# A change to a kernel

A Trainium2 kernel in raw Bass. Each change is traced through the code before it is run; then its result is given, and at the end why.

## The inputs

From the reference program:

~~~python
kernel_name = 'mk_prb_d1_jaxref_r8_a6d265'
~~~

The reference program's inputs, by name, type and shape:

~~~text
L0_attn_x: float32 [16, 256, 128]
L0_attn_Wq: float32 [128, 128]
L0_attn_bq: float32 [128]
L0_attn_Wl: float32 [128, 32]
L0_attn_bl: float32 [32]
L0_attn_Wk: float32 [32, 128]
L0_attn_bk: float32 [128]
L0_attn_Wv: float32 [32, 128]
L0_attn_bv: float32 [128]
L0_attn_Wo: float32 [128, 128]
L0_attn_bo: float32 [128]
L0_ffn_Wq: float32 [128, 256]
L0_ffn_bq: float32 [256]
L0_ffn_bn_gamma: float32 [32]
L0_ffn_bn_beta: float32 [32]
L0_ffn_sub_key0: float32 [32, 16]
L0_ffn_sub_key1: float32 [32, 16]
L0_ffn_expert_down: float32 [128, 128]
L0_ffn_expert_up: float32 [128, 128]
~~~

## The kernel

This version passes the check below. Parts that the changes do not touch are left out, as marked.

~~~python
from contextlib import ExitStack
import numpy as np
import concourse.bass as bass
from concourse import mybir
F32 = mybir.dt.float32
BF16 = mybir.dt.bfloat16
ALU = mybir.AluOpType
ACT = mybir.ActivationFunctionType
AX = mybir.AxisListType.X
P = 128
NEG = -1.0e20
C_ID, C_AVG, C_GRP = 0, 128, 256
C_ONE = C_GRP + 248
C_END = C_ONE + 32
def constants():
    c = np.zeros((P, C_END), np.float32)
    p = np.arange(P)
    c[p, C_ID + p] = 1.0
    c[:, C_AVG:C_AVG + P] = (p[:, None] % 32 == p[None, :] % 32) / 8.0
    c[p, C_GRP + 120 + p // 16] = 1.0
    c[:, C_ONE:C_END] = np.array([0x3F803F80], np.uint32).view(np.float32)
    return c
def program(nc, x, Wq, bq, Wl, bl, Wk, bk, Wv, bv, Wo, bo,
            fWq, fbq, gamma, beta, key0, key1, down, up, const, scratch, out):
    B, S, D = x.shape
    T = B * S
    NT = T // P
    CH = 512
    NC = T // CH
    TC = CH // P
    BT = S // P
    L = Wl.shape[1]
    H, DH = 16, 8
    NPAIR = H // 2
    SCALE = float(DH) ** -0.5
    VC = DH + 1
    VT = 2 * H * VC
    FH, FQ = 8, 32
    G = 2 * FH
    NK = 32
    TOP = 4
    KP = NK + TOP
    E = down.shape[0]
    TERMS = 6
    ROWS = TERMS * DH
    PARTS = 3
    RUNS = (((0, 0, 3), (3, 0, 1), (4, 0, 2)),
            ((0, 0, 2), (2, 0, 3), (5, 0, 1)))
    RING = 4
    LAG = 11
    LN_EPS, BN_EPS, NORM_EPS = 1e-5, 1e-5, 1e-12
# ... lines 52 to 54 left out
    with ctx:
        def sb(name, shape, dt=F32):
            return ctx.enter_context(nc.sbuf_tensor(name, shape, dt))
        def sem(name):
            return ctx.enter_context(nc.semaphore(name))
# ... lines 60 to 77 left out
        kblk = sb("kblk", [P, 8, NK])
        x_sb = sb("x_sb", [P, NT, D])
        xnT = sb("xnT", [P, T])
# ... lines 81 to 83 left out
        nm = ve
        eps = sb("eps", [P, 1])
# ... lines 86 to 89 left out
        fqT = sb("fqT", [P, 2, T])
        rn_t = sb("rn_t", [P, CH]); rn = sb("rn", [P, NT, G])
        QS = sb("QS", [P, RING, NPAIR, S], BF16)
        KS = sb("KS", [P, RING, NPAIR, S], BF16)
        negm = sb("negm", [P, 2, BT, 2, NPAIR])
        mpart = sb("mpart", [P, BT, 2, 2, NPAIR], BF16)
        mT = sb("mT", [2 * H, S], BF16)
        Eb = sb("Eb", [P, 4, 2 * BT * S])
        xn_sb = Eb[:, 0, :].rearrange("p (a t d) -> p a t d", a=2, t=TC)
        sq = [Eb[:, 1 - i, :].rearrange("p (r n) -> p r n", r=2) for i in range(2)]
        q32 = Eb[:, 2, :].rearrange("p (r n) -> p r n", r=2)
        r32 = Eb[:, 3, :].rearrange("p (r n) -> p r n", r=2)
        Osb = sb("Osb", [P, 2, S])
        rden = sb("rden", [P, BT * H]); on = sb("on", [P, BT, D]); onT = sb("onT", [P, S])
        ysb = sb("ysb", [P, 2, BT, D])
        NH = BT * FH
        s_sb = sb("s_sb", [P, NH, 2, KP]); r_sb = sb("r_sb", [P, NH, KP])
        top8 = sb("top8", [P, NH, 2, 8]); top4 = sb("top4", [P, NH, 8])
        ZW = NK + 3 * TOP
        z_sb = sb("z_sb", [P, NH, ZW])
        den = sb("den", [P, NH, 2]); dinv = sb("dinv", [P, NH, 2])
        cmp = sb("cmp", [P, NH, TOP, TOP]); cm2 = sb("cm2", [P, NH, TOP, 2])
        ties = sb("ties", [P, NH, 6]); rank = sb("rank", [P, 4, NH, TOP])
        p0 = sb("p0", [P, NH, TOP]); p0s = sb("p0s", [P, NH, 2]); p0r = sb("p0r", [P, 3, NH])
        dd = sb("dd", [P, NH]); a0 = sb("a0", [P, NH, TOP])
        prod = sb("prod", [P, BT, FH, TOP, NK])
        wgT = sb("wgT", [P, S])
        s_last = fqT[:, 0, 0:NH * 2 * KP].rearrange("p (h a k) -> p h a k", a=2, k=KP)
        wgT_last, onT_last = fqT[:, 1, 0:S], fqT[:, 1, S:2 * S]
        SI = [ctx.enter_context(nc.psum_tensor(f"SI{i}", [P, 1024], F32)) for i in range(2)]
        SJ = ctx.enter_context(nc.psum_tensor("SJ", [P, 1024], F32))
        bank = [ctx.enter_context(nc.psum_tensor(f"bank{i}", [P, 512], F32)) for i in range(2)]
        psO, psM = bank[0][:, :], bank[1][:, :]
        psX = [psO, SI[1][:, 512:1024]]
        def value_bank(c):
            return psV if c < NC - 1 else psX[0]
        psQ, psK, psV = SJ[:, 0:512], SJ[:, 512:1024], SI[1][:, 0:512]
        psW = psQ
        psF = [SI[0][:, 0:512], SI[0][:, 512:1024], psM]
        psN = [psO[:, 0:P], psM[:, 0:P], psO[:, 2 * P:3 * P], psO[:, 3 * P:4 * P]]
        psB = psM
        psG = [SJ[:, 0:512], SJ[:, 512:1024]]
        psS = [SI[0][:, 0:512], SI[0][:, 512:1024]]
        psT, psC, psP = SI[0][:, 0:S], SI[1][:, 0:512], SI[0][:, 512:512 + S]
        psY = SJ[:, :].rearrange("p (t z) -> p t z", t=2)[:, :, 0:D]
        FILTER = 2
        REPLACED = (0, 4, 10, 12, 16)
        names = (
            "w0 w w2 eps stats aggr std rstd nm xn xT xnT vzero vzero2 vone kone pad pad2 "
            "wl wl_ev wkv wkv_ev q q_ev k k_ev v v_ev f f_ev f_st "
            "hi_q hi_k r_q r_k mid_q mid_k lo_q lo_k spill0 spill1 "
            "kn1 kn2 kn3 kn4 kn5 krep kmm kblk dT downT "
            "ba bb bc bd bn dve_step "
            "ff sq n2 n2c n2r n2s rnT rn g g_ev "
            "si mx mh ms mt mt_ev mrow "
            "sj ex pv o_ev ct ct_ev rd on onp onT "
            "fs fs_ev t8 t4 mr z ze es fd fe "
            "cmp c2 tie rk sel p0 ps p1 p2 dd fa rest "
            "pr last_pr wt wt_ev wg y y_ev fin last_fin st0 st1 xb").split()
        s = {n: sem("s_" + n) for n in names}
        s_x = [sem(f"s_x{c}") for c in range(NC)]
        s_load = [sem(f"s_load{i}") for i in range(RING)]
        VSPLIT = 5
        def v_tiles(c0, c1):
            return vhat[:, VC + c0 * TC * VT:VC + c1 * TC * VT].rearrange("p (n v) -> p n v", v=2 * VC)
        block = ctx.enter_context(nc.Block())
        NSLOT = NPAIR * B
        N0 = NSLOT - LAG
        LB = B - 1
        def second(n):
            return SJ if n <= N0 else (SJ, SI[1], SI[0])[(n - N0) % 3]
        def col(v):
            return v.rearrange("(p a) -> p a", a=1)
        def four(v):
            return col(v).unsqueeze(0).to_broadcast([4, FQ, 1])
        W0LOADS = [(cst[:, :], const), (wl_sb[:, :], Wl), (wkv_in[:, 0, :], Wk), (wkv_in[:, 1, :], Wv),
                   (vecs[0:L, 6:7], col(bl))]
        WLOADS = [(fwq_sb[:, :], fWq), (wq_sb[:, :], Wq), (vecs[:, 0:1], col(bq)), (vecs[:, 1:2], col(bk)),
# ... lines 168 to 173 left out
        NSPILL = 2 * PARTS
        NLOAD = 2 * sum(len(runs) for runs in RUNS)
        @block.sync
        def _(sp):
            for c in range(NC):
                sp.dma_start(x_sb[:, TC * c:TC * (c + 1), :], xt[:, TC * c:TC * (c + 1), :]).then_inc(s_x[c], 16)
                if c == 0:
                    for dst, src in W0LOADS:
                        sp.dma_start(dst, src).then_inc(s["w0"], 16)
                if c == 1:
                    for dst, src in WLOADS:
                        sp.dma_start(dst, src).then_inc(s["w"], 16)
            for dst, src in W2LOADS:
                sp.dma_start(dst, src).then_inc(s["w2"], 16)
            for e in range(2):
                r0 = 64 * e + ROWS
                ones = KS[r0:r0 + 2, :, :, :].rearrange("p a r n -> p (a r n)").bitcast(F32)
                sp.dma_start(ones.rearrange("p (a n) -> p a n", n=32),
                             const[0:2, C_ONE:C_END].unsqueeze(1).to_broadcast([2, RING * NPAIR * S // 64, 32])).then_inc(s["kone"], 16)
            def spill(c):
                for part, nm in enumerate(("hi_", "mid_", "lo_")):
                    for t in range(2):
                        sp.wait_ge(s[nm + "qk"[t]], c + 1)
                        sp.dma_start(scratch[t, c, :, part],
                                     parts[:, c % 2, t, part, :]).then_inc(s[f"spill{c % 2}"], 16)
            def store(b):
                if b < LB - 1:
                    sp.wait_ge(s["fin"], b + 1)
                else:
                    sp.wait_ge(s["last_fin"], b - LB + 2)
                sp.dma_start(ot[:, BT * b:BT * (b + 1), :], ysb[:, b % 2, :, :]).then_inc(s[f"st{b % 2}"], 16)
            def load(b, e):
                c, o = b // 2, (b % 2) * S
                sp.wait_ge(s[f"spill{c % 2}"], 16 * NSPILL * (c // 2 + 1))
                if b >= RING:
                    sp.wait_ge(s["sj"], NPAIR * (b - RING + 1))
                for t, dst in ((0, QS[:, b % RING]), (1, KS[:, b % RING])):
                    for term, part, length in RUNS[t]:
                        r0 = 64 * e + DH * term
                        src = scratch[t, c, NPAIR * e:NPAIR * (e + 1), part:part + length].rearrange("r a d n -> (a d) r n")
                        sp.dma_start(dst[r0:r0 + DH * length], src[:, :, o:o + S]).then_inc(s_load[b % RING], 16)
            def max_rows(b):
                sp.wait_ge(s["mt_ev"], b + 1)
                for e in range(2):
                    r0 = 64 * e + ROWS
                    sp.dma_start(QS[r0:r0 + 2, b % RING, :, :], mT[H * e:H * (e + 1), :]).then_inc(s["mrow"], 16)
            for c in range(NC):
                spill(c)
                if 3 <= c < 7:
                    load((c - 3) // 2, (c - 3) % 2)
            for it in range(1, B + 4):
                if it <= B:
                    max_rows(it - 1)
                if it == 1:
                    load(2, 0)
                    load(2, 1)
                if it + 2 < B:
                    load(it + 2, 0)
                    load(it + 2, 1)
                if it >= 4:
                    store(it - 4)
            for e in range(2):
                sp.wait_ge(s[f"st{e}"], 16 * B // 2)
        @block.scalar
        def _(act):
            A = nc.scalar.activation
            def first_part(c, t):
                nm = "qk"[t]
                act.wait_ge(s[nm + "_ev"], c + 1)
                if c >= 2 and t == 0:
                    act.wait_ge(s[f"spill{c % 2}"], 16 * NSPILL * (c // 2))
                A(parts[:, c % 2, t, 0, :], q32[:, t, :], ACT.Copy).then_inc(s["hi_" + nm], 1)
            def second_part(c, t):
                nm = "qk"[t]
                act.wait_ge(s["r_" + nm], c + 1)
                A(parts[:, c % 2, t, 1, :], r32[:, t, :], ACT.Copy).then_inc(s["mid_" + nm], 1)
            def features(c, r):
                i = 2 * c + r
                act.wait_ge(s["f"], i + 1)
                A(fqT[:, r, c * CH:(c + 1) * CH], psF[i % 3], ACT.Identity, bias=vecs[:, 4 + r:5 + r]).then_inc(s["f_ev"], 1)
            def deviations(c):
                act.wait_ge(s["aggr"], c + 1)
                if c == 0:
                    act.wait_ge(s["eps"], 1)
                A(sd[:, TC * c:TC * (c + 1)], mv[:, TC * c:TC * (c + 1), 1], ACT.Sqrt, bias=eps[:, :]).then_inc(s["std"], 1)
            def normalise(c):
                act.wait_ge(s["nm"], c + 1)
                if c >= 2:
                    act.wait_ge(s["xT"], c - 1)
                for t in range(TC):
                    n = TC * c + t
                    last = A(xn_sb[:, c % 2, t, :], x_sb[:, n, :], ACT.Identity, bias=nm[:, n:n + 1], scale=rs[:, n:n + 1])
                last.then_inc(s["xn"], 1)
            deviations(0)
            act.wait_ge(s["wl"], 1)
            A(wlT[:, :], psW[0:L, 0:P], ACT.Copy).then_inc(s["wl_ev"], 1)
            normalise(0)
            act.wait_ge(s["wkv"], 1)
# ... lines 272 to 282 left out
                if c + 2 < NC:
                    deviations(c + 2)
                second_part(c, 0)
                second_part(c, 1)
                if c == 4:
                    act.wait_ge(s["kn2"], 1)
                    A(keys_n[:, :, 1], keys_n[:, :, 0], ACT.Sqrt).then_inc(s["kn3"], 1)
            act.wait_ge(s["dT"], 1)
            A(downT[:, :], psX[0][:, 0:E], ACT.Copy).then_inc(s["downT"], 1)
            features(NC - 1, 0)
            features(NC - 1, 1)
            first_part(NC - 1, 0)
            act.wait_ge(s["bc"], 1)
            A(bnv[:, 6:7], bnv[:, 5:6], ACT.Sqrt).then_inc(s["bd"], 1)
            first_part(NC - 1, 1)
            def best_four(b, t):
                hs = slice(FH * t, FH * (t + 1))
                act.wait_ge(s["t8"], 2 * b + t + 1)
                if b >= 1:
                    act.wait_ge(s["mr"], 4 * b)
                A(top4[:, hs, 0:TOP], top8[:, hs, 1, 0:TOP], ACT.Copy).then_inc(s["t4"], 1)
            for slot in range(NSLOT):
                k = slot % 8
                if FILTER <= slot < FILTER + NC:
                    c = slot - FILTER
                    if c == 0:
                        act.wait_ge(s["bn"], 1)
                        act.wait_ge(s["xT"], NC)
                    if c >= 2:
                        act.wait_ge(s["n2"], c - 1)
                    A(sq[c % 2], fqT[:, :, c * CH:(c + 1) * CH], ACT.Square,
                      bias=bnv[:, 8:9], scale=bnv[:, 7:8]).then_inc(s["sq"], 1)
                    if c == 2:
                        second_part(NC - 1, 0)
                        second_part(NC - 1, 1)
                    act.wait_ge(s["g"], c + 1)
                    A(gT[:, c * CH:(c + 1) * CH], psG[c % 2], ACT.Gelu).then_inc(s["g_ev"], 1)
                b = slot // 8 - 1
                if k in (2, 3) and 0 <= b < B:
                    t = k - 2
                    act.wait_ge(s["fs"], 2 * b + t + 1)
                    act.wait_ge(s["pad"], 1)
                    if b >= 1:
                        act.wait_ge(s["mr"], 4 * b)
                        act.wait_ge(s["sel"], b)
                    A(s_sb[:, FH * t:FH * (t + 1), :, 0:NK].rearrange("p h a k -> p (h a) k"),
                      psM.rearrange("p (g k) -> p g k", k=NK), ACT.Copy).then_inc(s["fs_ev"], 1)
                m = slot - LAG - 6
                if m >= 0 and m % 4 == 0 and m // 4 < 2 * B:
                    q = m // 4
                    act.wait_ge(s["pv"], 2 * q + 2)
                    if q >= 2:
                        act.wait_ge(s["ct"], q // 2)
                    A(Osb[:, q % 2, :], psO[:, (q % 2) * S:(q % 2 + 1) * S], ACT.Copy).then_inc(s["o_ev"], 1)
                bw = (slot - LAG - 10) // 8
                if k == 5 and 0 <= bw < B:
                    act.wait_ge(s["wt"], 2 * (bw + 1))
                    if bw >= 1:
                        act.wait_ge(s["y"], bw)
                    A(wgT[:, :], psM[:, 0:S], ACT.Copy).then_inc(s["wt_ev"], 1)
                ba = (slot - LAG - 12) // 8
                if k == 7 and 0 <= ba < B:
                    act.wait_ge(s["onp"], ba + 1)
                    if ba >= 1:
                        act.wait_ge(s["y"], ba)
                    A(onT[:, :], psM[:, 0:S], ACT.Identity, bias=vecs[:, 9:10]).then_inc(s["onT"], 1)
                by = (slot - LAG - 13) // 8
                if k == 0 and 0 <= by < B:
                    act.wait_ge(s["y"], by + 1)
                    if by >= 2:
                        act.wait_ge(s[f"st{by % 2}"], 16 * (by // 2))
                    A(ysb[:, by % 2, :, :].rearrange("p t d -> p (t d)"), psM[:, 0:S], ACT.Copy).then_inc(s["y_ev"], 1)
                n = slot - LAG
                if 0 <= n < NPAIR * B:
# ... lines 357 to 366 left out
                if k == 5 and 0 <= bw < B:
# ... lines 368 to 370 left out
                    A(heads, psM.rearrange("p (c r) -> p c r", r=32)[:, :, 0:2 * VC].rearrange("p c (u v) -> p c u v", u=2),
                      ACT.Copy).then_inc(s["ct_ev"], 1)
                if k == 0 and 0 <= b < B:
                    act.wait_ge(s["mt"], b + 1)
                    if b >= 1:
                        act.wait_ge(s["mrow"], 32 * b)
                    A(mT[:, :], psM[0:2 * H, 0:S], ACT.Copy).then_inc(s["mt_ev"], 1)
                if k == 6 and slot < NPAIR * B:
                    fb = fqT[:, :, slot // 8 * S:(slot // 8 + 1) * S]
                    A(fb, fb, ACT.Identity, bias=bnv[:, 8:9], scale=bnv[:, 7:8]).then_inc(s["ff"], 1)
                if slot == FILTER + NC:
                    act.wait_ge(s["n2r"], NC // 2)
                    A(rn_t[:, :], rn_t[:, :], ACT.Sqrt).then_inc(s["n2s"], 1)
                if k == 5 and 0 <= b < B:
                    act.wait_ge(s["z"], b + 1)
                    A(z_sb[:, :, :], z_sb[:, :, :], ACT.Exp).then_inc(s["ze"], 1)
            def weights(n):
                act.wait_ge(s["sj"], n + 1)
                act.wait_ge(s["pv"], (n - 4) // 2 + 1)
                A(Eb[:, n % 4, :], second(n)[:, :], ACT.Exp).then_inc(s["ex"], 1)
            def last_scores(t):
                act.wait_ge(s["fs"], 2 * LB + t + 1)
                A(s_last[:, FH * t:FH * (t + 1), :, 0:NK].rearrange("p h a k -> p (h a) k"),
                  psS[t].rearrange("p (g k) -> p g k", k=NK), ACT.Copy).then_inc(s["fs_ev"], 1)
            def outputs(q):
                act.wait_ge(s["pv"], 2 * q + 2)
                act.wait_ge(s["ct"], q // 2)
                A(Osb[:, q % 2, :], psO[:, (q % 2) * S:(q % 2 + 1) * S], ACT.Copy).then_inc(s["o_ev"], 1)
            def heads_turned(b, src, dst):
                act.wait_ge(s["onp"], b + 1)
                if b < LB:
                    act.wait_ge(s["y"], b)
                A(dst[:, :], src, ACT.Identity, bias=vecs[:, 9:10]).then_inc(s["onT"], 1)
            def finished(b, src):
                act.wait_ge(s["y"], b + 1)
                act.wait_ge(s[f"st{b % 2}"], 16 * (b // 2))
                A(ysb[:, b % 2, :, :], src, ACT.Copy).then_inc(s["y_ev" if b < LB - 1 else "last_fin"], 1)
            in_bank = psM[:, 0:S].rearrange("p (t d) -> p t d", d=D)
            finished(LB - 2, in_bank)
            act.wait_ge(s["pad2"], 1)
            last_scores(0)
            act.wait_ge(s["mt"], B)
            act.wait_ge(s["mrow"], 32 * LB)
            A(mT[:, :], psM[0:2 * H, 0:S], ACT.Copy).then_inc(s["mt_ev"], 1)
            weights(N0)
            last_scores(1)
# ... lines 417 to 435 left out
        def _(pe):
            mm = nc.tensor.matmul
            turn = nc.tensor.transpose
            def project_qk(c):
                xc = xnT[:, c * CH:(c + 1) * CH]
                pe.wait_ge(s["xnT"], c + 1)
                if c >= 1:
                    pe.wait_ge(s["q_ev"], c)
                mm(psQ, wq_sb[:, :], xc, start=True, stop=True).then_inc(s["q"], 1)
                if c >= 1:
                    pe.wait_ge(s["k_ev"], c)
                mm(psK, wkv[:, 0, :], xc, start=True, stop=True).then_inc(s["k"], 1)
            def project_f(c):
                for r in range(2):
                    i = 2 * c + r
                    if i >= 3:
                        pe.wait_ge(s["f_ev"], i - 2)
                    mm(psF[i % 3], fwq_sb[:, r * P:(r + 1) * P], xnT[:, c * CH:(c + 1) * CH],
                       start=True, stop=True).then_inc(s["f"], 1)
            def project_v(c):
                xc = xnT[:, c * CH:(c + 1) * CH]
                if c == NC - 1:
                    pe.wait_ge(s["downT"], 1)
                elif c >= 1:
                    pe.wait_ge(s["v_ev"], c)
                for t in range(TC):
                    last = mm(value_bank(c)[:, t * P:(t + 1) * P], xc[:, t * P:(t + 1) * P], wkv[:, 1, :], start=True, stop=True)
                last.then_inc(s["v"], 1)
            def turn_x(c):
                pe.wait_ge(s["xn"], c + 1)
                if c >= 2:
                    pe.wait_ge(s["xnT"], c - 1)
                for t in range(TC):
                    last = turn(psX[c % 2][:, t * P:(t + 1) * P], xn_sb[:, c % 2, t, :], ident)
                last.then_inc(s["xT"], 1)
            pe.wait_ge(s["w0"], NW0)
            mm(psW[0:L, 0:P], wl_sb[:, :], ident, start=True, stop=True).then_inc(s["wl"], 1)
            pe.wait_ge(s["wl_ev"], 1)
            mm(psW[:, 0:2 * D], wlT[:, :], wkv_in[:, :, :].rearrange("p a d -> p (a d)"), start=True, stop=True)
            for a in range(2):
                last = mm(psW[:, 2 * D + a:2 * D + a + 1], wkv_in[:, a, :], vecs[0:L, 6:7], start=True, stop=True)
            last.then_inc(s["wkv"], 1)
            turn_x(0)
            pe.wait_ge(s["w"], NW)
            pe.wait_ge(s["wkv_ev"], 1)
            def bn_mean():
                pe.wait_ge(s["ba"], 1)
                pe.wait_ge(s["f_ev"], 2 * NC)
                for r in range(2):
                    last = mm(psB[:, 0:1], avg, fmv[:, r, 0:1], start=(r == 0), stop=(r == 1))
                last.then_inc(s["ba"], 1)
            def bn_variance():
                pe.wait_ge(s["bb"], 1)
                for r in range(2):
                    last = mm(psB[:, 2:3], avg, bnv[:, 2 + r:3 + r], start=(r == 0), stop=(r == 1))
                last.then_inc(s["bb"], 1)
            for c in range(NC - 1):
                project_qk(c)
                project_f(c)
                turn_x(c + 1)
                project_v(c)
            pe.wait_ge(s["w2"], NW2)
            mm(psX[0][:, 0:E], down_sb[:, :], ident, start=True, stop=True).then_inc(s["dT"], 1)
            pe.wait_ge(s["xnT"], NC)
            project_f(NC - 1)
            project_qk(NC - 1)
            project_v(NC - 1)
            bn_mean()
            pe.wait_ge(s["q_ev"], NC)
            mm(psG[0], downT[:, :], xnT[:, 0:CH], start=True, stop=True).then_inc(s["g"], 1)
            bn_variance()
            def si(n):
                b, pr = n // NPAIR, n % NPAIR
                if pr == 0:
                    pe.wait_ge(s_load[b % RING], 16 * NLOAD * (b // RING + 1))
                if n == 0:
                    pe.wait_ge(s["f_ev"], 2 * NC)
                elif n == 1:
                    pe.wait_ge(s["v_ev"], NC - 1)
                else:
                    pe.wait_ge(s["mx"], n - 1)
                for t in range(BT):
                    for e in range(2):
                        r = slice(64 * e, 64 * e + ROWS)
                        last = mm(SI[n % 2][:, (e * BT + t) * S:(e * BT + t + 1) * S],
                                  QS[r, b % RING, pr, t * P:(t + 1) * P], KS[r, b % RING, pr, :], start=True, stop=True)
                last.then_inc(s["si"], 1)
            def norms(c):
                pe.wait_ge(s["sq"], c + 1)
                if c == 0:
                    pe.wait_ge(s["v_ev"], NC)
                elif c == 2:
                    pe.wait_ge(s["kblk"], 1)
                elif c >= 4 and c % 2 == 0:
                    pe.wait_ge(s["n2c"], 1 if c == 4 else c // 2)
                for r in range(2):
                    at = C_GRP + 120 - G * (c % 2) - 8 * r
                    for j in range(TC):
                        last = mm(psN[c // 2][32 * j:32 * j + 32, :], cst[:, at:at + 32],
                                  sq[c % 2][:, r, j * P:(j + 1) * P], start=(c % 2 + r == 0), stop=(c % 2 + r == 2),
                                  tile_position=(0, 32 * j), skip_group_check=True)
                last.then_inc(s["n2"], 1)
            def sj(n):
                b, pr = n // NPAIR, n % NPAIR
                if pr == 0:
                    pe.wait_ge(s["mrow"], 32 * (b + 1))
                if n == 0:
                    pe.wait_ge(s["kone"], 32)
                    pe.wait_ge(s["g_ev"], NC)
                elif n <= N0:
                    pe.wait_ge(s["ex"], n)
                elif n == N0 + 1:
                    pe.wait_ge(s["mx"], NSLOT)
                elif n == N0 + 2:
                    pe.wait_ge(s["fs_ev"], 2 * B)
                else:
                    pe.wait_ge(s["ex"], n - 2)
                for t in range(BT):
                    for e in range(2):
                        r = slice(64 * e, 64 * e + ROWS + 2)
                        last = mm(second(n)[:, (e * BT + t) * S:(e * BT + t + 1) * S],
                                  KS[r, b % RING, pr, t * P:(t + 1) * P],
                                  QS[r, b % RING, pr, :], start=True, stop=True)
                last.then_inc(s["sj"], 1)
            def values(g):
                b = g // 4
                pe.wait_ge(s["ex"], 2 * g + 2)
                q, u = g // 2, g % 2
                if g == 0:
                    pe.wait_ge(s["rn"], 1)
                    pe.wait_ge(s["v_ev"], NC)
                elif q >= 1 and u == 0:
                    pe.wait_ge(s["o_ev"], q)
                for t in range(BT):
                    for c in range(4):
                        h = 8 * (q % 2) + 2 * c + u
                        v0 = VC + (BT * b + t) * VT + 2 * VC * h - VC * u
                        e0 = ((c % 2) * BT + t) * S
                        last = mm(psO[32 * c:32 * c + 2 * VC, (q % 2) * S:(q % 2 + 1) * S], vhat[:, v0:v0 + 2 * VC],
                                  Eb[:, (2 * g + c // 2) % 4, e0:e0 + S], start=(u + t == 0), stop=(u + t == BT),
                                  tile_position=(0, 32 * c), skip_group_check=True)
                last.then_inc(s["pv"], 1)
            def turn_maxima(b):
                pe.wait_ge(s["ms"], b + 1)
                if b >= 2:
                    pe.wait_ge(s["y_ev"], b - 1)
                for t in range(BT):
                    last = mm(psM[0:2 * H, t * P:(t + 1) * P], mpart[:, t, :, :, :].rearrange("p e a r -> p (e a r)"),
                              ident_b, start=True, stop=True)
                last.then_inc(s["mt"], 1)
            def scores(b, t, dst):
                tok = (BT * b + t) * P
                for r in range(2):
                    last = mm(dst[:, 256 * r:256 * (r + 1)], fqT[:, r, tok:tok + P],
                              kblk[:, :, :].rearrange("p g k -> p (g k)"), start=True, stop=True)
                last.then_inc(s["fs"], 1)
            def turn_products(t, dst):
                for h in range(FH):
                    last = mm(dst[:, t * P:(t + 1) * P], prod[:, t, h, :, :].rearrange("p i j -> p (i j)"), ident,
                              start=(h == 0), stop=(h == FH - 1), is_transpose=True)
                last.then_inc(s["wt"], 1)
            def turn_outputs(b, dst):
                pe.wait_ge(s["o_ev"], 2 * (b + 1))
                if b < LB - 1:
                    pe.wait_ge(s["wt_ev"], b + 1)
                elif b == LB - 1:
                    pe.wait_ge(s["wg"], LB)
                for t in range(BT):
                    for q in range(2):
                        last = turn(dst[:, (2 * t + q) * P:(2 * t + q + 1) * P], Osb[:, q, t * P:(t + 1) * P], ident)
                last.then_inc(s["ct"], 1)
            def turn_heads(b, dst):
                pe.wait_ge(s["on"], b + 1)
                for t in range(BT):
                    last = turn(dst[:, t * P:(t + 1) * P], on[:, t, :], ident)
                last.then_inc(s["onp"], 1)
            def finish(b):
                pe.wait_ge(s["onT"], b + 1)
                pe.wait_ge(s["wg"], b + 1)
                for t in range(BT):
                    mm(psM[:, t * D:(t + 1) * D], onT[:, t * P:(t + 1) * P], wo_sb[:, :], start=True, stop=False)
                    last = mm(psM[:, t * D:(t + 1) * D], wgT[:, t * P:(t + 1) * P], up_sb[:, :], start=False, stop=(b < LB - 1))
                    if b == LB - 1:
                        last = mm(psM[:, t * D:(t + 1) * D], ident, x_sb[:, BT * b + t, :], start=False, stop=True)
                last.then_inc(s["y"], 1)
            si(0)
            for slot in range(NSLOT):
                k = slot % 8
                if slot == FILTER + NC + 1:
                    pe.wait_ge(s["n2s"], 1)
                    for t in range(NC // 2):
                        last = turn(psO[:, t * P:(t + 1) * P], rn_t[:, t * P:(t + 1) * P], ident)
                    last.then_inc(s["rnT"], 1)
                n = slot - LAG
                if n >= 0:
                    sj(n)
                b = (slot - LAG - 12) // 8
                if k == 7 and 0 <= b < B:
                    turn_heads(b, psM)
                m = slot - LAG - 3
                if m >= 0 and m % 2 == 0:
                    values(m // 2)
                if slot < NPAIR * B - 1:
                    si(slot + 1)
                if FILTER <= slot < FILTER + NC:
                    norms(slot - FILTER)
                c = slot + 1 if slot == 0 else slot
                if slot != 1 and c < NC:
                    if c >= 2:
                        pe.wait_ge(s["g_ev"], c - 1)
                    else:
                        pe.wait_ge(s["k_ev"], NC)
                    mm(psG[c % 2], downT[:, :], xnT[:, c * CH:(c + 1) * CH], start=True, stop=True).then_inc(s["g"], 1)
                if slot == 2:
                    pe.wait_ge(s["bn"], 1)
                    pe.wait_ge(s["krep"], 1)
                    mm(psM[:, 0:NK], keys_rep[:, :, :, :].rearrange("k h a d -> k (h a d)"), cst[0:NK, 0:NK],
                       start=True, stop=True).then_inc(s["kmm"], 1)
                b = slot // 8 - 1
                if k == 0 and 0 <= b < B:
                    turn_maxima(b)
                if k in (1, 2) and 0 <= b < B:
                    if b == 0 and k == 1:
                        pe.wait_ge(s["kblk"], 1)
                    if k == 1:
                        pe.wait_ge(s["mt_ev"], b + 1)
                        pe.wait_ge(s["ff"], b + 1)
                    else:
                        pe.wait_ge(s["fs_ev"], 2 * b + 1)
                    scores(b, k - 1, psM)
                b = (slot - LAG - 8) // 8
                if k in (3, 4) and 0 <= b < B:
                    t = k - 3
                    pe.wait_ge(s["pr"], 4 * b + 2 * t + 2)
                    if t == 0:
                        pe.wait_ge(s["fs_ev"], 2 * (b + 2))
                    turn_products(t, psM)
                b = (slot - LAG - 10) // 8
                if k == 5 and 0 <= b < B:
                    turn_outputs(b, psM)
                b = (slot - LAG - 12) // 8
                if k == 7 and 0 <= b < B:
                    finish(b)
            pe.wait_ge(s["mx"], NSLOT - 1)
            pe.wait_ge(s["ff"], B)
            for t in range(BT):
                scores(LB, t, psS[t])
            sj(N0)
            turn_maxima(LB)
            values(4 * LB - 3)
            sj(N0 + 1)
            sj(N0 + 2)
            values(4 * LB - 2)
            sj(N0 + 3)
            pe.wait_ge(s["mt_ev"], B)
            pe.wait_ge(s["pr"], 4 * LB - 2)
            turn_products(0, psM)
            sj(N0 + 4)
            sj(N0 + 5)
            values(4 * LB - 1)
            pe.wait_ge(s["pr"], 4 * LB)
            turn_products(1, psM)
# ... lines 698 to 714 left out
            pe.wait_ge(s["wg"], B)
            pe.wait_ge(s["xb"], 4)
            for t in range(BT):
                mm(psY[:, t, :], wgT_last[:, t * P:(t + 1) * P], up_sb[:, :], start=True, stop=False)
                mm(psY[:, t, :], ident, x_sb[:, BT * LB + t, :], start=False, stop=False)
            turn_heads(LB, psP)
            finish(LB - 1)
            pe.wait_ge(s["onT"], B)
            for t in range(BT):
                last = mm(psY[:, t, :], onT_last[:, t * P:(t + 1) * P], wo_sb[:, :], start=False, stop=True)
            last.then_inc(s["y"], 1)
        @block.vector
        def _(dve):
            V = nc.vector
            step = [0]
            V.memset(eps[:, :], LN_EPS).then_inc(s["eps"], 1)
            V.memset(vhat[:, VC + VSPLIT * TC * VT:], 0.0).then_inc(s["vzero2"], 1)
            dve.wait_ge(s["vzero2"], 1)
            V.memset(v_tiles(VSPLIT, NC)[:, :, DH:VC], 1.0).then_inc(s["vone"], 1)
            def chain(i):
                step[0] += 1
                i.then_inc(s["dve_step"], 1)
                dve.wait_ge(s["dve_step"], step[0])
            def q_ev(c):
                dve.wait_ge(s["q"], c + 1)
                if c == 0:
                    dve.wait_ge(s["w"], NW)
                if c >= 1:
                    dve.wait_ge(s["r_q"], c)
                    dve.wait_ge(s["hi_q"], c)
                V.tensor_scalar(q32[:, 0, :], psQ, vecs[:, 0:1], SCALE, ALU.add, ALU.mult).then_inc(s["q_ev"], 1)
            def k_ev(c):
                dve.wait_ge(s["k"], c + 1)
                if c >= 1:
                    dve.wait_ge(s["r_k"], c)
                    dve.wait_ge(s["hi_k"], c)
                V.tensor_scalar(q32[:, 1, :], psK, vecs[:, 8:9], None, ALU.add).then_inc(s["k_ev"], 1)
            def v_rows(c):
                dve.wait_ge(s["v"], c + 1)
                if c == 0:
                    dve.wait_ge(s["vone"], 2)
                V.tensor_copy(v_tiles(c, c + 1)[:, :, 0:DH], value_bank(c).rearrange("p (n v) -> p n v", v=DH)).then_inc(s["v_ev"], 1)
            def moments(c):
                dve.wait_ge(s_x[c], 16)
                tiles = range(TC * c, TC * (c + 1))
                for n in tiles:
                    last = V.bn_stats(st6[:, n, :], x_sb[:, n, :])
                last.then_inc(s["stats"], 1)
                dve.wait_ge(s["stats"], c + 1)
                for n in tiles:
                    last = V.bn_aggr(mv[:, n, :], st6[:, n, :])
                last.then_inc(s["aggr"], 1)
            def scales(c):
                dve.wait_ge(s["std"], c + 1)
                V.reciprocal(rs[:, TC * c:TC * (c + 1)], sd[:, TC * c:TC * (c + 1)]).then_inc(s["rstd"], 1)
                dve.wait_ge(s["rstd"], c + 1)
                V.scalar_tensor_tensor(nm[:, TC * c:TC * (c + 1)], mv[:, TC * c:TC * (c + 1), 0], -1.0,
                                       rs[:, TC * c:TC * (c + 1)], ALU.mult, ALU.mult).then_inc(s["nm"], 1)
            def x_rows(c):
                dve.wait_ge(s["xT"], c + 1)
                V.tensor_copy(xnT[:, c * CH:(c + 1) * CH], psX[c % 2]).then_inc(s["xnT"], 1)
            def feature_moments(c):
                for r in range(2):
                    dve.wait_ge(s["f_ev"], 2 * c + r + 1)
                    V.bn_stats(fst[:, r, c, :], fqT[:, r, c * CH:(c + 1) * CH]).then_inc(s["f_st"], 1)
            moments(0)
            scales(0)
# ... lines 782 to 784 left out
            def bn_shift():
                dve.wait_ge(s["ba"], 2)
                chain(V.tensor_copy(bnv[:, 4:5], psB[:, 0:1]))
                chain(V.tensor_scalar(bnv[:, 10:12], fmv[:, :, 0], bnv[:, 4:5], None, ALU.subtract))
                chain(V.tensor_tensor(bnv[:, 12:14], bnv[:, 10:12], bnv[:, 10:12], ALU.mult))
                V.tensor_tensor(bnv[:, 2:4], bnv[:, 12:14], fmv[:, :, 1], ALU.add).then_inc(s["bb"], 1)
            def bn_deviation():
                dve.wait_ge(s["bb"], 2)
                V.tensor_scalar(bnv[:, 5:6], psB[:, 2:3], BN_EPS, None, ALU.add).then_inc(s["bc"], 1)
            def bn_scale():
                dve.wait_ge(s["w2"], NW2)
                V.tensor_scalar(bnv[:, 10:11], bnv[:, 4:5], -1.0, None, ALU.mult)
                dve.wait_ge(s["bd"], 1)
                chain(V.reciprocal(bnv[:, 14:15], bnv[:, 6:7]))
                chain(V.tensor_tensor(bnv[:, 7:8], bnv[:, 14:15], vecs[:, 2:3], ALU.mult))
                V.tensor_scalar(bnv[:, 8:9], bnv[:, 10:11], bnv[:, 7:8], vecs[:, 3:4], ALU.mult, ALU.add).then_inc(s["bn"], 1)
# ... lines 801 to 829 left out
            def inverse_squares(i):
                dve.wait_ge(s["n2"], 2 * i + 2)
                V.tensor_scalar(rn_t[:, i * P:(i + 1) * P], psN[i], NORM_EPS ** 2, None, ALU.max)\
                    .then_inc(s["n2c"], 1)
                dve.wait_ge(s["n2c"], i + 1)
                V.reciprocal(rn_t[:, i * P:(i + 1) * P], rn_t[:, i * P:(i + 1) * P]).then_inc(s["n2r"], 1)
            for slot in range(NSLOT):
                k = slot % 8
                b = slot // 8 - 1
                if slot < NPAIR * B:
# ... lines 840 to 843 left out
                    V.tensor_reduce(negm[:, bb % 2, :, :, pr].rearrange("p t e -> p e t"),
                                    SI[slot % 2][:, :].rearrange("p (e t j) -> p e t j", e=2, j=S),
                                    axis=AX, op=ALU.max, negate=True).then_inc(s["mx"], 1)
                b = slot // 8 - 1
                if slot == 3:
                    dve.wait_ge(s["kmm"], 1)
                    V.tensor_tensor(kblk[:, :, :], psM[:, 0:NK].unsqueeze(1).to_broadcast([P, 8, NK]),
                                    grp.unsqueeze(2).to_broadcast([P, 8, NK]), ALU.mult).then_inc(s["kblk"], 1)
                if FILTER + 2 <= slot <= FILTER + NC and slot % 2 == 0:
                    inverse_squares((slot - FILTER - 2) // 2)
                if slot == FILTER + NC + 1:
                    dve.wait_ge(s["rnT"], 1)
                    for i in range(NC // 2):
                        last = V.tensor_copy(rn[:, 2 * TC * i:2 * TC * (i + 1), :].rearrange("p (c t) g -> p t c g", t=TC),
                                             psO[:, i * P:(i + 1) * P].rearrange("p (t c g) -> p t c g", t=TC, g=G))
                    last.then_inc(s["rn"], 1)
                if k in (2, 3) and 0 <= b < B:
                    t = k - 2
                    dve.wait_ge(s["fs_ev"], 2 * b + t + 1)
                    if b >= 1:
                        dve.wait_ge(s["sel"], b)
                        dve.wait_ge(s["t4"], 2 * b)
                    for h in range(FH * t, FH * (t + 1)):
# ... lines 867 to 878 left out
                if k in (4, 5, 6, 7) and 0 <= b < B:
# ... lines 880 to 884 left out
                    for h in range(REPLACED[quarter], REPLACED[quarter + 1]):
# ... lines 886 to 889 left out
                        last = V.match_replace(r_sb[:, h, :], top4[:, h, :], s_sb[:, h, 1, :], NEG)
                    last.then_inc(s["mr"], 1)
                b = (slot - LAG - 10) // 8
                if k == 5 and 0 <= b < B:
# ... lines 894 to 898 left out
                if k == 0 and 0 <= b < B:
                    dve.wait_ge(s["ze"], b + 1)
                    dve.wait_ge(s["mr"], 4 * b + 4)
                    V.scalar_tensor_tensor(r_sb[:, :, 0:NK], r_sb[:, :, 0:NK], NEG, z_sb[:, :, 0:NK],
                                           ALU.is_equal, ALU.mult).then_inc(s["es"], 1)
            def gated(b, src, dst):
                dve.wait_ge(s["wt"], 2 * (b + 1))
                V.tensor_tensor(dst[:, :], src, gT[:, b * S:(b + 1) * S], ALU.mult).then_inc(s["wg"], 1)
            def normalised(b, src):
                dve.wait_ge(s["ct"], b + 1)
                ct = src.rearrange("p (c r) -> p c r", r=32)[:, :, 0:2 * VC].rearrange("p c (u v) -> p c u v", u=2)
                dve.wait_ge(s["onp"], b)
                V.reciprocal(rden[:, :].rearrange("p (c u) -> p c u", u=2), ct[:, :, :, DH]).then_inc(s["rd"], 1)
                dve.wait_ge(s["rd"], b + 1)
                V.tensor_tensor(on[:, :, :].rearrange("p t (c u v) -> p (t c) u v", u=2, v=DH), ct[:, :, :, 0:DH],
                                rden[:, :].rearrange("p (c u) -> p c u", u=2).unsqueeze(3).to_broadcast([P, BT * H // 2, 2, DH]),
                                ALU.mult).then_inc(s["on"], 1)
            def second_half(b):
                dve.wait_ge(s["ze"], b + 1)
                dve.wait_ge(s["mr"], 4 * b + 4)
                V.scalar_tensor_tensor(r_sb[:, :, 0:NK], r_sb[:, :, 0:NK], NEG, z_sb[:, :, 0:NK],
                                       ALU.is_equal, ALU.mult).then_inc(s["es"], 1)
            second_half(LB - 1)
            dve.wait_ge(s["sel"], LB)
            dve.wait_ge(s["t4"], 2 * LB)
            for t in range(2):
                dve.wait_ge(s["fs_ev"], 2 * LB + t + 1)
                for h in range(FH * t, FH * (t + 1)):
                    for a in range(2):
                        last = V.max(top8[:, h, a, :], s_last[:, h, a, 0:NK])
                last.then_inc(s["t8"], 1)
            for t in range(2):
                dve.wait_ge(s["t4"], 2 * LB + t + 1)
                dve.wait_ge(s["pr"], 4 * LB - 2 * (1 - t))
                for h in range(FH * t, FH * (t + 1)):
                    last = V.match_replace(r_sb[:, h, :], top4[:, h, :], s_last[:, h, 1, :], NEG)
                last.then_inc(s["mr"], 2)
            dve.wait_ge(s["y"], LB - 1)
            gated(LB - 1, psM[:, 0:S], wgT)
# ... lines 938 to 940 left out
            V.tensor_tensor(cmp[:, :, :, :], best.unsqueeze(2).to_broadcast([P, NH, TOP, TOP]),
                            first.unsqueeze(3).to_broadcast([P, NH, TOP, TOP]), ALU.subtract).then_inc(s["cmp"], 1)
            V.tensor_tensor(ties[:, :, 0:3], first[:, :, 1:4], first[:, :, 0:3], ALU.subtract)
            V.tensor_tensor(ties[:, :, 3:5], first[:, :, 2:4], first[:, :, 0:2], ALU.subtract)
# ... lines 945 to 954 left out
            for i, (lo, n, at) in enumerate(((1, 3, 0), (2, 2, 3), (3, 1, 5))):
                dve.wait_ge(s["rk"], 4 * LB + i + 1)
                V.tensor_tensor(rank[:, 0, :, lo:TOP], rank[:, 0, :, lo:TOP], ties[:, :, at:at + n], ALU.add).then_inc(s["rk"], 1)
            dve.wait_ge(s["rk"], 4 * LB + 4)
            V.tensor_scalar(rank[:, 1, :, :], rank[:, 0, :, :], float(TOP), None, ALU.is_lt).then_inc(s["sel"], 1)
            second_half(LB)
            dve.wait_ge(s["fa"], LB)
# ... lines 962 to 970 left out
            for t in range(2):
                hs = slice(FH * t, FH * (t + 1))
                V.tensor_tensor(prod[:, t, :, :, :], r_sb[:, hs, 0:NK].unsqueeze(2).to_broadcast([P, FH, TOP, NK]),
                                a0[:, hs, :].unsqueeze(3).to_broadcast([P, FH, TOP, NK]), ALU.mult).then_inc(s["last_pr"], 1)
                dve.wait_ge(s["last_pr"], 2 * t + 1)
                dve.wait_ge(s["rest"], B)
# ... lines 977 to 981 left out
        def _(pool):
            V = nc.gpsimd
            TT = V.tensor_tensor
            V.memset(vhat[:, 0:VC + VSPLIT * TC * VT], 0.0).then_inc(s["vzero"], 1)
            pool.wait_ge(s["vzero"], 1)
            V.memset(v_tiles(0, VSPLIT)[:, :, DH:VC], 1.0).then_inc(s["vone"], 1)
            V.memset(s_sb[:, :, :, NK:KP], NEG)
            V.memset(top4[:, :, TOP:8], NEG).then_inc(s["pad"], 1)
            def biased(i):
                part = slice(i * NT // 4, (i + 1) * NT // 4)
                TT(x_sb[:, part, :], x_sb[:, part, :], bo_sb[:, :].unsqueeze(1).to_broadcast([P, NT // 4, D]), ALU.add)\
                    .then_inc(s["xb"], 1)
# ... lines 994 to 1025 left out
            def gated(b):
                pool.wait_ge(s["wt_ev"], b + 1)
                if b == 0:
                    pool.wait_ge(s["g_ev"], NC)
                TT(wgT[:, :], wgT[:, :], gT[:, b * S:(b + 1) * S], ALU.mult).then_inc(s["wg"], 1)
            def with_input(b):
                pool.wait_ge(s["y_ev"], b + 1)
                if b % 4 == 0:
                    pool.wait_ge(s["xb"], b // 4 + 1)
                TT(ysb[:, b % 2, :, :], ysb[:, b % 2, :, :], x_sb[:, BT * b:BT * (b + 1), :], ALU.add).then_inc(s["fin"], 1)
            def normalised(b):
                pool.wait_ge(s["rd"], b + 1)
                pool.wait_ge(s["ct_ev"], b + 1)
                if b >= 1:
                    pool.wait_ge(s["onp"], b)
                TT(on[:, :, :].rearrange("p t (c u v) -> p (t c) u v", u=2, v=DH), heads[:, :, :, 0:DH],
                   rden[:, :].rearrange("p (c u) -> p c u", u=2).unsqueeze(3).to_broadcast([P, BT * H // 2, 2, DH]),
                   ALU.mult).then_inc(s["on"], 1)
# ... lines 1044 to 1058 left out
                    def per(a, n):
                        return rb[:, :, a:a + 1].to_broadcast([P, NH, n])
# ... lines 1061 to 1087 left out
                    V.tensor_scalar(rank[:, 1, :, :], rank[:, 0, :, :], float(TOP), None, ALU.is_lt).then_inc(s["sel"], 1)
# ... lines 1089 to 1154 left out
            def each(a, n):
                return rb[:, :, a:a + 1].to_broadcast([P, NH, n])
# ... lines 1157 to 1176 left out
NAMES = ["L0_attn_x", "L0_attn_Wq", "L0_attn_bq", "L0_attn_Wl", "L0_attn_bl", "L0_attn_Wk", "L0_attn_bk",
         "L0_attn_Wv", "L0_attn_bv", "L0_attn_Wo", "L0_attn_bo", "L0_ffn_Wq", "L0_ffn_bq", "L0_ffn_bn_gamma",
         "L0_ffn_bn_beta", "L0_ffn_sub_key0", "L0_ffn_sub_key1", "L0_ffn_expert_down", "L0_ffn_expert_up"]
BY_HEAD = ("L0_attn_Wq", "L0_attn_bq", "L0_attn_Wk", "L0_attn_bk")
def head_order(a):
    return a.reshape(-1, 2, 2, 2, 2, 8).transpose(0, 3, 1, 4, 2, 5).reshape(a.shape)
def kernel(**inputs):
# ... lines 1184 to 1187 left out
    for name in NAMES:
# ... lines 1189 to 1191 left out
        args.append(nc.dram_tensor(name, a.shape, mybir.dt.from_np(a.dtype), kind="ExternalInput").ap())
    arrays["const"] = constants()
    args.append(nc.dram_tensor("const", (P, C_END), F32, kind="ExternalInput").ap())
    shape = inputs["L0_attn_x"].shape
    args.append(nc.dram_tensor("qk_parts", (2, shape[0] // 2, 16, 3, 8, 512), BF16, kind="Internal").ap())
    args.append(nc.dram_tensor("out", shape, F32, kind="ExternalOutput").ap())
# ... lines 1198 to 1200 left out
~~~

## The check

Each version is built for the chip and then run in the instruction-level simulator with its race detector on. The run must end, and the outputs must be finite and agree with the reference within bounds. A version can fail by a data race, a semaphore race, a deadlock, NaN or inf, wrong values, a read of memory that it has not written, or a refusal by the build. The simulator fills memory that was never written with NaN and refuses most reads of bytes that still belong to an earlier tile.

## Change 1, to the kernel above

~~~diff
--- before.py
+++ after.py
@@ -129,6 +129,7 @@
         psN = [psO[:, 0:P], psM[:, 0:P], psO[:, 2 * P:3 * P], psO[:, 3 * P:4 * P]]
         psB = psM
         psG = [SJ[:, 0:512], SJ[:, 512:1024]]
+        psH = [psM, psO]
         psS = [SI[0][:, 0:512], SI[0][:, 512:1024]]
         psT, psC, psP = SI[0][:, 0:S], SI[1][:, 0:512], SI[0][:, 512:512 + S]
         psY = SJ[:, :].rearrange("p (t z) -> p t z", t=2)[:, :, 0:D]
@@ -295,6 +296,9 @@
             act.wait_ge(s["bc"], 1)
             A(bnv[:, 6:7], bnv[:, 5:6], ACT.Sqrt).then_inc(s["bd"], 1)
             first_part(NC - 1, 1)
+            def filter_scores(t, src):
+                A(s_sb[:, FH * t:FH * (t + 1), :, 0:NK].rearrange("p h a k -> p (h a) k"),
+                  src.rearrange("p (g k) -> p g k", k=NK), ACT.Copy).then_inc(s["fs_ev"], 1)
             def best_four(b, t):
                 hs = slice(FH * t, FH * (t + 1))
                 act.wait_ge(s["t8"], 2 * b + t + 1)
@@ -318,15 +322,16 @@
                     act.wait_ge(s["g"], c + 1)
                     A(gT[:, c * CH:(c + 1) * CH], psG[c % 2], ACT.Gelu).then_inc(s["g_ev"], 1)
                 b = slot // 8 - 1
-                if k in (2, 3) and 0 <= b < B:
-                    t = k - 2
-                    act.wait_ge(s["fs"], 2 * b + t + 1)
+                if b == 0 and k in (2, 3):
+                    act.wait_ge(s["fs"], k - 1)
                     act.wait_ge(s["pad"], 1)
-                    if b >= 1:
-                        act.wait_ge(s["mr"], 4 * b)
-                        act.wait_ge(s["sel"], b)
-                    A(s_sb[:, FH * t:FH * (t + 1), :, 0:NK].rearrange("p h a k -> p (h a) k"),
-                      psM.rearrange("p (g k) -> p g k", k=NK), ACT.Copy).then_inc(s["fs_ev"], 1)
+                    filter_scores(k - 2, psM)
+                if k == 2 and 1 <= b < B:
+                    act.wait_ge(s["fs"], 2 * b + 2)
+                    act.wait_ge(s["mr"], 4 * b)
+                    act.wait_ge(s["sel"], b)
+                    for t in range(2):
+                        filter_scores(t, psH[t])
                 m = slot - LAG - 6
                 if m >= 0 and m % 4 == 0 and m // 4 < 2 * B:
                     q = m // 4
@@ -389,7 +394,7 @@
                 act.wait_ge(s["pv"], (n - 4) // 2 + 1)
                 A(Eb[:, n % 4, :], second(n)[:, :], ACT.Exp).then_inc(s["ex"], 1)
             def last_scores(t):
-                act.wait_ge(s["fs"], 2 * LB + t + 1)
+                act.wait_ge(s["fs"], 2 * LB + 2)
                 A(s_last[:, FH * t:FH * (t + 1), :, 0:NK].rearrange("p h a k -> p (h a) k"),
                   psS[t].rearrange("p (g k) -> p g k", k=NK), ACT.Copy).then_inc(s["fs_ev"], 1)
             def outputs(q):
@@ -589,6 +594,17 @@
                     last = mm(dst[:, 256 * r:256 * (r + 1)], fqT[:, r, tok:tok + P],
                               kblk[:, :, :].rearrange("p g k -> p (g k)"), start=True, stop=True)
                 last.then_inc(s["fs"], 1)
+            def paired_scores(b, dst):
+                for i in range(4):
+                    r, turned = i // 2, i % 2
+                    for e in range(2):
+                        t = e ^ turned
+                        tok = (BT * b + t) * P
+                        rows = slice(64 * e, 64 * (e + 1))
+                        at = 256 * r + 128 * e
+                        last = mm(dst[t][:, at:at + 128], fqT[rows, r, tok:tok + P],
+                                  kblk[rows, 4 * e:4 * (e + 1), :].rearrange("p g k -> p (g k)"), start=True, stop=True)
+                last.then_inc(s["fs"], 2)
             def turn_products(t, dst):
                 for h in range(FH):
                     last = mm(dst[:, t * P:(t + 1) * P], prod[:, t, h, :, :].rearrange("p i j -> p (i j)"), ident,
@@ -633,10 +649,13 @@
                 if k == 7 and 0 <= b < B:
                     turn_heads(b, psM)
                 m = slot - LAG - 3
-                if m >= 0 and m % 2 == 0:
+                if m >= 0 and m % 2 == 0 and k != 2:
                     values(m // 2)
                 if slot < NPAIR * B - 1:
                     si(slot + 1)
+                if m >= 0 and k == 2:
+                    pe.wait_ge(s["fs_ev"], 2 * (slot // 8))
+                    values(m // 2)
                 if FILTER <= slot < FILTER + NC:
                     norms(slot - FILTER)
                 c = slot + 1 if slot == 0 else slot
@@ -654,15 +673,19 @@
                 b = slot // 8 - 1
                 if k == 0 and 0 <= b < B:
                     turn_maxima(b)
-                if k in (1, 2) and 0 <= b < B:
-                    if b == 0 and k == 1:
+                if b == 0 and k in (1, 2):
+                    if k == 1:
                         pe.wait_ge(s["kblk"], 1)
-                    if k == 1:
-                        pe.wait_ge(s["mt_ev"], b + 1)
-                        pe.wait_ge(s["ff"], b + 1)
+                        pe.wait_ge(s["mt_ev"], 1)
+                        pe.wait_ge(s["ff"], 1)
                     else:
-                        pe.wait_ge(s["fs_ev"], 2 * b + 1)
-                    scores(b, k - 1, psM)
+                        pe.wait_ge(s["fs_ev"], 1)
+                    scores(0, k - 1, psM)
+                if k == 1 and 1 <= b < B:
+                    pe.wait_ge(s["mt_ev"], b + 1)
+                    pe.wait_ge(s["ff"], b + 1)
+                    pe.wait_ge(s["o_ev"], 2 * b - 1)
+                    paired_scores(b, psH)
                 b = (slot - LAG - 8) // 8
                 if k in (3, 4) and 0 <= b < B:
                     t = k - 3
@@ -678,8 +701,7 @@
                     finish(b)
             pe.wait_ge(s["mx"], NSLOT - 1)
             pe.wait_ge(s["ff"], B)
-            for t in range(BT):
-                scores(LB, t, psS[t])
+            paired_scores(LB, psS)
             sj(N0)
             turn_maxima(LB)
             values(4 * LB - 3)
~~~

### Trace

1. Hunks in order.
- `psH = [psM, psO]` names the two single-bank tensors `bank[1]` and `bank[0]`.
- ScalarE gains `filter_scores(t, src)`, which writes `s_sb` and increments `fs_ev`.
- In the ScalarE loop, b == 0 keeps the two-step copy from `psM`. For b >= 1, both halves are copied at k == 2 from `psH[0]` and `psH[1]`.
- `last_scores` waits for `fs` >= 2*LB + 2 for both halves.
- `paired_scores` issues eight K=64 matmuls and adds 2 to `fs`.
- `values` at k == 2 moves behind `si(slot + 1)` and behind a wait on `fs_ev`.
- PE scores: b == 0 is as before; b >= 1 issues `paired_scores(b, psH)` at k == 1 with a new `o_ev` wait, and nothing at k == 2.
- The tail uses `paired_scores(LB, psS)`.

2. Sizes. `xt` chunks of 512 tokens and the spill and load code `3 <= c < 7` fit S = 256, BT = 2, with `psM[:, 0:S]` half a bank. B stays symbolic where possible. NSLOT = 8B. In the loop, b = slot//8 - 1 reaches B - 2, and LB = B - 1 is done by the tail.

3. Does splitting the contraction keep the value? `kblk` is keys times `grp`, and `constants()` sets `c[p, C_GRP + 120 + p // 16] = 1`. Rows 0-63 are therefore nonzero only for g = 0..3, and rows 64-127 only for g = 4..7. The old matmul wrote column 256r + 32g + k. The new one writes at = 256r + 128e with g from 4e to 4e+3, the same columns, and the dropped rows contributed zeros.
Coverage by i: i=0 gives (r0, e0, t0), (r0, e1, t1); i=1 gives (r0, e0, t1), (r0, e1, t0); i=2 and 3 repeat that for r=1. Each bank gets at = 0, 128, 256, 384. Complete.

4. Operands. `fqT[64:128, r, tok:tok+128]` and `kblk[64:128, 4:8, :]` start on the same partition 64, as the `QS`/`KS` slices of `si` do for e = 1. Both are F32 in SBUF, and the output is 128 fp32 columns inside one bank. Every matmul has start and stop true. A start clears has_written bits over the bank, not data (the Trainium skill, "PSUM — Partial Sum Buffer"), so earlier columns survive.

5. Row tiles. Can two matmuls of different row tiles write one bank together? The same page says different row tiles must not access one bank × quadrant at the same time, and that software must keep them apart. The issue order is e0→t0, e1→t1, e0→t1, e1→t0, e0→t0, e1→t1, e0→t1, e1→t0. The second and third both write bank t1 from rows 64-127 and then rows 0-63; the fourth and fifth do so on bank t0, and the sixth and seventh on bank t1. No semaphore stands between them.
Third against first: same row tile, so the third streams only after the first has. The second started just behind the first, so its end may overlap the third's start by a few nanoseconds. Matmuls start and complete in program order, but that does not exclude a short overlap. The exposure is real on paper: `si` and `sj` give each e its own bank, while this code hands a bank over three times. The bytes are disjoint in every handover. Whether the check's detector counts two in-order TensorE writes with disjoint columns as a conflict is not settled by the printed lines. This stays open.

6. `psO` before the paired write. `values(g)` runs at slot 14 + 2g. At slot 8(b+1)+1 the last one issued is g = 4b - 3, so q = 2b - 2 with u = 1, and its group is closed (`stop=(u + t == BT)`). For b=1: slot 17, g=1, q=0. The wait is `o_ev` >= 2b - 1 = 1, the copy of q = 0. For b=2: slot 25, g=5, q=2, wait 3. All copies of `psO` to `Osb` have completed, so no accumulator is lost. The `rn` transposes in `psO` were read by VectorE before `values(0)`, which waits for `rn`.

7. `psO` after it. The next writer is `values(4b - 2)` at k == 2, behind `fs_ev` >= 2*(slot // 8) = 2b + 2. For slot 18 that is 4, reached after both halves of b=1. k == 2 slots have even m, so the new branch calls each g that the old branch now skips, once. Slot 10 has m = -4 and is skipped.
`values` writes partitions 32c..32c+17, and `Osb` copies all 128. The remaining rows now hold finite scores instead of older data; `heads` and `normalised` take only `0:2 * VC` of each 32, so they are dropped.

8. `psM`. Entry to the paired write is behind `mt_ev` >= b + 1, as before. The next writer, `turn_products` at k == 3, waits `fs_ev` >= 2*(b' + 2). At slot 19, b' = 0 and the value is 4: both copies are done.

9. Counts. `fs` is 2 after b=0, 4 after b=1, 2LB after the loop, and 2LB + 2 after the tail. ScalarE waits 2b + 2, then 2LB + 2; these match. `fs_ev` still rises once per half on one engine, so VectorE's `2 * b + t + 1` keeps its meaning. `s_sb` is overwritten after `mr` >= 4b and `sel` >= b, and both half-copies follow these waits. The b == 0 writes keep the `pad` wait.

10. Can the new waits close a cycle? At slot 17 PE waits for `o_ev` 1. ScalarE produces it in slot 17 before its own exp, needing `pv` 2 from PE slot 16. For later q = 2b - 2 it also needs `ct` b - 1, issued at slot 8b + 5. Both come earlier.
At slot 18 PE waits for `fs_ev` 4. ScalarE needs `fs` 4 (slot 17), `mr` 4 (VectorE slots 12-15) and `sel` 1. VectorE can keep going, because `si(19)` is issued before the wait. ScalarE's exp of slot 17, n = 6, needs `sj` 7 and buffer reuse after `pv` 2, both already issued. Nothing ahead of the copies in ScalarE's order needs `values(2)`. The GpSimd lines behind `sel` are partly left out; the old ScalarE wait for `sel` stood in the same slot.

11. Tail. `mx` >= NSLOT - 1 covers the reduce of `si(NSLOT - 2)`, the last in `SI[0]`, so both `psS` halves are free; `ff` >= B covers `fqT`. The last loop `values` is 4LB - 4 and the tail continues at 4LB - 3. `sj(N0 + 2)` still waits for `fs_ev` 2B before `SI[0]` is reused. The row-tile handovers of step 5 recur here.

12. Weighing. Arithmetic, counts, ordering against other engines, and progress all close. The riskiest new access is the write of `psO`, closed before by `pe.wait_ge(s["o_ev"], 2 * b - 1)` and after by the `fs_ev` wait in front of `values`. One doubt remains, the unsynchronised row-tile handover within a bank; if it is counted, it would be met as a PSUM bank conflict. The forecast is a pass, with a data race as the alternative.

Verdict before the run: it passes the check (chance of passing: 72 in 100).

### Result

The version failed with a data race.

~~~text
PsumBankConflict: PSUM bank conflict (core 0): PE WRITE(bank0) and the earlier PE WRITE(bank0) both use PSUM bank 6, partitions 0-31, and nothing orders them: the earlier instruction is PE instruction #312 and engine PE is only synchronized with PE instructions through #302. PSUM collision: two Tensor Engine matmuls from different row tiles (stationary operands at SBUF partitions 64 and 0, tiling mode 64x128) write the same PSUM bank quadrant (partitions 0-127 and 0-127) without ordering. The PE array runs different row tiles of one tiling mode concurrently; on trn2 this is NRT error 1004 (PSUM_COLLISION) at 4 or more fp32 columns per matmul and silently wrong sums at 1-2 columns.
Prior Instruction I-2082 :  PE Matmult out=[dt.float32@bank0_set+128:[[512, 128], [1, 128]]] in=[dt.float32@kblk_set+16512:[[256, 64], [1, 128]], dt.float32@fqT_set+524672:[[8192, 64], [1, 128]]] start_tensor_calc=True stop_tensor_calc=True tile_size=(64, 128) tile_position=(64, 0) 
Current Instruction I-2083 :  PE Matmult out=[dt.float32@bank0_set:[[512, 128], [1, 128]]] in=[dt.float32@kblk_set:[[256, 64], [1, 128]], dt.float32@fqT_set+384:[[8192, 64], [1, 128]]] start_tensor_calc=True stop_tensor_calc=True tile_size=(64, 128) tile_position=(0, 0) 
~~~

## Trying a fix

Step 5 found it: I-2082 (rows 64, `bank0` column 128) and I-2083 (rows 0, column 0) are its second and third matmuls, both on `psO`, PSUM bank 6. Each bank handover between row tiles needs a completion wait; regrouping leaves one per call, covering the tail's `psS` too.

~~~diff
--- before.py
+++ after.py
@@ -597,5 +597,8 @@
             def paired_scores(b, dst):
                 for i in range(4):
-                    r, turned = i // 2, i % 2
+                    r, turned = i % 2, i // 2
+                    if i == 2:
+                        last.then_inc(s["fs"], 1)
+                        pe.wait_ge(s["fs"], 2 * b + 1)
                     for e in range(2):
                         t = e ^ turned
@@ -605,5 +608,5 @@
                         last = mm(dst[t][:, at:at + 128], fqT[rows, r, tok:tok + P],
                                   kblk[rows, 4 * e:4 * (e + 1), :].rearrange("p g k -> p (g k)"), start=True, stop=True)
-                last.then_inc(s["fs"], 2)
+                last.then_inc(s["fs"], 1)
             def turn_products(t, dst):
                 for h in range(FH):
~~~

The first four matmuls keep row tile e on bank t = e; the swap follows a wait for the fourth, and matmuls complete in order. `fs` starts at 2b, reaches 2b + 1 midway and 2b + 2 at the end, which is what both ScalarE copies await, so its printed counts stand. The tensor queue waits only on its own issued work, so no cycle arises. The remaining risk is a second fault in the `psO` reuse or the unprinted lines, hidden until now. Chance of passing: 86 in 100.

The patched version passed the check.

The run confirms that the wait and the regrouping cure the reported fault under this check; the patched version was not run on a chip. "Regrouping leaves one per call" is true of the wait but not of the handovers: each of the two banks is handed over once, and one wait serves both. The fifth matmul can no longer overlap the fourth. Giving each e its own bank, as `si` does, would need other ScalarE copies. Neither the wait nor the regrouping was tested alone.

## Why change 1 failed

Different row tiles must not access one PSUM bank × quadrant at the same time, and software must order them; the Trainium skill's PSUM page states this. Disjoint columns are no exemption.

Before the change, the matmuls of `scores` contracted all 128 partitions, so no two row tiles existed there.

A chip would be harmed too. The PSUM page records error 1004 for two TensorE writes from different row tiles at 4 or more fp32 columns, and each write here has 128.

The trace in hindsight. Step 5 reached the exact pair, cited the rule and found no semaphore, then left the matter open because the writes are in order and "The bytes are disjoint in every handover". Neither point is an exemption. The PSUM page reports collisions between two TensorE writes from different row tiles, although it also says that matmuls start and complete in program order. It says to guard by bank × quadrant, not by address.

The "few nanoseconds" estimate does not excuse the overlap either. The packing measurements on the TensorE page show matmuls of different row tiles starting about 4 ns apart and running together.

Step 5 also counted only adjacent handovers. The first and fourth matmuls share bank t0 from different row tiles, also with no wait. In all, each of the two banks changed row tile three times per call; in the patched version each changes once, behind a wait.

`si` shows another safe form: column offset `(e * BT + t) * S` gives each e its own bank. Step 12 should have ranked the handover as the finding. The tail call with `psS` had the same shape, and the patch in `paired_scores` covers it. Steps 6, 7 and 9, on which the reuse of `psO` and the counts of `fs` rest, hold.

To carry over. When a change splits a matmul's contraction into row tiles, here at partitions 0 and 64, list the output bank of each matmul in issue order. Two row tiles writing one bank × quadrant with nothing but queue order between them can collide, even at disjoint columns and in program order.
